# A change to a kernel

A Trainium2 kernel in raw Bass. Each change is traced through the code before it is run; then its result is given, and at the end why.

## The inputs

From the reference program:

~~~python
kernel_name = 'mk_adj_resnorm_d1_adj_r2_8d99d3'
~~~

The reference program's inputs, by name, type and shape:

~~~text
x: float32 [2048, 256]
adj: int32 [2048, 2048]
nodemask: int32 [2048]
L0_gnn_h_target: float32 [2048, 256]
L0_gnn_ln1_scale: float32 [256]
L0_gnn_ln1_bias: float32 [256]
L0_gnn_Wq: float32 [256, 256]
L0_gnn_bq: float32 [256]
L0_gnn_Wk: float32 [256, 256]
L0_gnn_bk: float32 [256]
L0_gnn_Wv: float32 [256, 256]
L0_gnn_bv: float32 [256]
L0_gnn_Wo: float32 [256, 256]
L0_gnn_bo: float32 [256]
L0_gnn_ln2_scale: float32 [256]
L0_gnn_ln2_bias: float32 [256]
L0_gnn_W1: float32 [256, 1024]
L0_gnn_W2: float32 [1024, 256]
~~~

## The kernel

This version passes the check below. Parts that the changes do not touch are left out, as marked.

~~~python
from contextlib import ExitStack
import concourse.bass as bass
from concourse import mybir
ALU = mybir.AluOpType
ACT = mybir.ActivationFunctionType
AX = mybir.AxisListType
F32 = mybir.dt.float32
F16 = mybir.dt.float16
BF16 = mybir.dt.bfloat16
I32 = mybir.dt.int32
U32 = mybir.dt.uint32
P = 128
EPS = 1e-5
NEG = -1e30
LOWEST = -3.0e38
ds = bass.ds
def graph_attention(nc, x, adj, nodemask, h_target, ln1_scale, ln1_bias, Wq, bq, Wk, bk, Wv, bv, Wo, bo,
                    ln2_scale, ln2_bias, W1, W2, out):
    N, D = x.shape
    H = 8
    HD = D // H
    DF = W1.shape[1]
    TILES = N // P
    DK = D // P
    FK = DF // P
    CH = 512
    CT = CH // P
    CHUNKS = N // CH
    Q_SCALE = 1.0 / float(HD) ** 0.5
    KV = 2 * D
# ... lines 31 to 34 left out
    ROOM = [P * sum(s >= d for s in SLOTS) for d in CLASSES]
    ORDER = list(range(TILES - 1, -1, -1))
    PICKS = 16
    EXT = 2 + PICKS
    COLS = sum(2 + s for s in SLOTS)
    col_of = [sum(2 + s for s in SLOTS[:i]) for i in range(TILES)]
# ... lines 41 to 46 left out
    KEY = 4096
    STEEP = 1.0e7
    CELLS = QUARTERS * UB
    AR = 6
    ER = 8
    COMPARED = [0, 1, 2, 3, 10, 14]
    TR = 13
    CR = 3
    YR = 2
    QR = 6
    OWN_RING = 8
    LEAD = 6
    EDGES_LEAD = 4
    RAMP = 0.35
    DIRECT = 4
    PIECE = 5
    RAMP_ROWS, STEP_ROWS = 3, 6.5
    RING = 52
    RING_BEGIN = 16
    KV_SLOTS = TILES
    WARM = 32
    HALF = N // 2
    HPG = 4
    GROUPS = H // HPG
    LR = 4
    DENSE_UNITS = TILES * H
    STAT_COLS = TILES * 7
    ctx = ExitStack()
    with ctx:
        def sb(name, shape, dt=F32):
            return ctx.enter_context(nc.sbuf_tensor(name, shape, dt))
        def sem(name):
            return ctx.enter_context(nc.semaphore(name))
        kv_dram = nc.dram_tensor("kv_scratch", (N + 1, KV), F32).ap()
# ... lines 81 to 84 left out
        minus_half = sb("minus_half", [P, 8])
# ... lines 86 to 89 left out
        numbers = sb("numbers", [P, P], I32)
        classes = sb("classes", [P, NCLS], I32)
        room = sb("room", [1, NCLS])
        target_number = sb("target_number", [P, CELLS], I32)
        node_i = sb("node_i", [TILES, P], I32)
        node_rows = sb("node_rows", [TILES, P])
        node = sb("node", [P, TILES])
        node_target = sb("node_target", [P, QUARTERS, UB], I32)
# ... lines 98 to 106 left out
        row_zero = sb("row_zero", [1, KV])
        bias_rows = sb("bias_rows", [P, KV], BF16)
        cand = sb("cand", [P, 2, SEGS * 8])
        cand_i = sb("cand_i", [P, SEGS * 8], I32)
        cand_source = sb("cand_source", [P, SEGS * 8], I32)
        ext = sb("ext", [P, CELLS, EXT])
        found = sb("found", [P, CELLS, PICKS])
        tally = sb("tally", [P, 2, CELLS])
        capped = sb("capped", [P, CELLS], I32)
# ... lines 116 to 119 left out
        rank_i = sb("rank_i", [P, CELLS], I32)
        rank_hi = sb("rank_hi", [P, CELLS], I32)
        rank_lo = sb("rank_lo", [P, CELLS], I32)
        places = sb("places", [P, COLS], U32)
        place_mask = sb("place_mask", [P, COLS])
        place_value = sb("place_value", [P, COLS])
        tally_row = sb("tally_row", [P, 1])
        crowded = sb("crowded", [1, NCLS])
        faults = sb("faults", [1, 2])
        edge_total = sb("edge_total", [1, 1])
        dense_flag = sb("dense_flag", [1, 1], I32)
        w1_sb = sb("w1_sb", [P, DK, DF])
        w2_sb = sb("w2_sb", [P, FK, D])
        wo_sb = sb("wo_sb", [P, DK, D])
        tab = sb("tab", [P, TR, TAB])
# ... lines 135 to 142 stand in the diff
        inverse = sb("inverse", [P, H])
        context = sb("context", [P, CR, D])
        ctx_t = sb("ctx_t", [P, 2, DK, P])
        h2 = sb("h2", [P, 2, D])
        h2_t = sb("h2_t", [P, 2, DK, P])
        gelu_t = sb("gelu_t", [P, 2, FK, P])
        y_sum = sb("y_sum", [P, 2, D])
        y_out = sb("y_out", [P, YR, D])
        stats_late = sb("stats_late", [P, 2, 6])
# ... lines 152 to 159 stand in the diff
        edges = arena[:, at:at + ER * N // 2].bitcast(BF16).rearrange("p (r n) -> p r n", r=ER)
        at += ER * N // 2
        row_number = arena[0:1, at - 2 * N:at].bitcast(I32).rearrange("p (r n) -> p r n", r=2)
        assert at <= RING_BEGIN * KV
        at = RING_BEGIN * KV
        adj_sb = [arena[:, at:at + N].bitcast(I32), w1_sb[:, :, :].rearrange("p k n -> p (k n)").bitcast(I32),
                  w2_sb[:, :, :].rearrange("p k n -> p (k n)").bitcast(I32), arena[:, at + N:at + 2 * N].bitcast(I32),
                  own_t[:, :, :, :].rearrange("p r k n -> p (r k n)").bitcast(I32),
                  gelu_t[:, :, :, :].rearrange("p r f n -> p (r f n)").bitcast(I32)]
        assert len(adj_sb) == AR
        at += 2 * N
        kv_out = arena[:, at:at + KV_SLOTS * KV].rearrange("p (r n) -> p r n", r=KV_SLOTS)
        at += KV_SLOTS * KV
# ... lines 173 to 180 left out
        bits = arena[:, at:at + UB * P].bitcast(I32).rearrange("p (b n) -> p b n", b=UB)
# ... lines 182 to 184 left out
        assert at <= RING * KV
# ... lines 186 to 189 left out
        wkv = tab_flat[:, at:at + DK * KV].rearrange("p (k n) -> p k n", k=DK)
        at += DK * KV
        bkv_bc = tab_flat[:, at:at + KV]
        at += KV
# ... lines 194 to 212 left out
        adj_tile = gelu_t[:, :, :, :].rearrange("p r f n -> p (r f n)").bitcast(I32)
        ctx_part = h2[:, :, :].rearrange("p r n -> p (r n)")
# ... lines 215 to 217 left out
        assert at <= RING * KV
# ... lines 219 to 234 left out
        wq_loaded = sem("wq_loaded")
        late_loaded = sem("late_loaded")
        bias_loaded = sem("bias_loaded")
        x_loaded = [sem(f"x_loaded{c}") for c in range(CHUNKS)]
        node_loaded = sem("node_loaded")
        target_loaded = sem("target_loaded")
        adj_loaded = [sem(f"adj_loaded{r}") for r in range(AR)]
        rows_copied = sem("rows_copied")
        const_step = sem("const_step")
        ident_ready = sem("ident_ready")
# ... lines 245 to 252 stand in the diff
        rstd_ready = sem("rstd_ready")
        normed = sem("normed")
        h_turned = sem("h_turned")
        h_copied = sem("h_copied")
        projected = sem("projected")
        kv_read = sem("kv_read")
        bias_step = sem("bias_step")
        bias_ready = sem("bias_ready")
        kv_saved = sem("kv_saved")
        own_turned = sem("own_turned")
# ... lines 263 to 291 left out
        gathered = [[sem(f"gathered{m}_{a}") for a, _ in pieces_of(m)] for m in range(TILES)]
# ... lines 293 to 295 left out
        score_step = sem("score_step")
        shifted = sem("shifted")
        exp_done = sem("exp_done")
        share_step = sem("share_step")
        weigh_step = sem("weigh_step")
        context_ready = sem("context_ready")
        ctxt_turned = sem("ctxt_turned")
        ctxt_copied = sem("ctxt_copied")
        attn_ready = sem("attn_ready")
        y_sum_ready = sem("y_sum_ready")
# ... lines 306 to 312 stand in the diff
        y_ready = sem("y_ready")
        h2_turned = sem("h2_turned")
        h2_copied = sem("h2_copied")
        hidden_ready = sem("hidden_ready")
        gelu_ready = sem("gelu_ready")
        ff_ready = sem("ff_ready")
        y_saved = [sem(f"y_saved{r}") for r in range(YR)]
        late_done = sem("late_done")
        rows_ready = sem("rows_ready")
        kt_turned = sem("kt_turned")
# ... lines 323 to 362 left out
        def wait_marked(eng, t):
            compared = sum(o <= t for o in COMPARED)
# ... lines 365 to 390 left out
        def steps_until(step):
            return RAMP * (min(step, -1) + EDGES_LEAD + 1) + max(step + 1, 0)
        all_work = sum(work_in(w) for w in stretches)
        edge_work, work_done = {}, 0.0
        for step in range(-LEAD, TILES + 1):
            target = all_work * min(1.0, steps_until(step) / steps_until(TILES - 3))
            edge_work[step] = []
            while step >= -EDGES_LEAD and stretches and (any(w[1] <= step + (3 if w[0] == VALUES else 4) for w in stretches) or
                                 work_done + work_in(stretches[0]) / 2 < target):
                work_done += work_in(stretches[0])
                edge_work[step].append(stretches.pop(0))
        first_use = {}
        for step, some in edge_work.items():
            for stage, m, a, _ in some:
                if stage == KEYS and a == 0:
                    first_use[m] = step
        own_work = {}
        for step in range(-LEAD, TILES + 1):
            done = sum(len(some) for some in own_work.values())
            own_work[step] = [m for m in range(done, TILES) if first_use[m] <= step + 2]
        own_next = len(own_work[-LEAD])
        rows_to_fetch = [(m, -1) for m in range(own_next)]
        for m in range(TILES):
            rows_to_fetch += [(m, j) for j in range(SLOTS[ORDER[m]])]
            for _ in range(2 if m == 0 else 1):
# ... lines 416 to 419 left out
        for step in range(-LEAD, TILES + 1):
            soon = ([(m, -1) for some in range(-LEAD, step + 2) for m in own_work.get(some, [])] +
                    [(m, b - 1) for some in range(-LEAD, step + 2) for stage, m, _, b in edge_work.get(some, []) if stage == KEYS])
            rows_by = max([rows_by + (RAMP_ROWS if step < 0 else STEP_ROWS)] + [rows_to_fetch.index(row) + 1 for row in soon])
            fetched_by[step] = min(len(rows_to_fetch), int(rows_by))
        stat_groups, group_at, column_of = [], {}, {}
        def add_group(key, some):
# ... lines 427 to 429 left out
            if some:
                group_at[key] = len(stat_groups)
                stat_groups.append((begin, len(column_of)))
        for lo in (0, TILES):
            if lo:
                for o in range(TILES, 2 * TILES):
                    add_group(("own", o), [("own", o)])
            for step in range(-LEAD, TILES + 1):
                some = [("own", own_of(lo + m)) for m in own_work[step]]
                if 0 <= step + 1 < TILES:
                    some.append(("res", lo + step + 1))
                if step > 0:
                    some.append(("y", lo + step - 1))
                add_group((lo, step), some)
        group_of = {row: g for g, (a, b) in enumerate(stat_groups) for row, c in column_of.items() if a <= c < b}
        assert len(column_of) == STAT_COLS
        def edge_rows(m):
            return kv_ring[:, ring_at[m]:ring_at[m] + SLOTS[ORDER[m]], :]
        def node_of(n):
            if n >= TILES:
                return node[:, n - TILES:n - TILES + 1]
            at = col_of[ORDER[n]] + 1
            return place_value[:, at:at + 1]
        @block.sync
        def _(sp):
            def load_x(c):
                sp.dma_start(tok[:, c, :, :], x.rearrange("(c t p) d -> p c t d", p=P, t=CT)[:, c, :, :]).then_inc(x_loaded[c], 16)
            def load_adj(t):
                if t >= AR:
# ... lines 459 to 482 left out
            for dst, a in ((bqo[:, 0:D], bq), (bqo[:, D:KV], bo)):
# ... lines 484 to 488 left out
            sp.dma_start(wq_sb[:, :, :], Wq.rearrange("(k p) n -> p k n", p=P)).then_inc(wq_loaded, 16)
# ... lines 490 to 502 left out
            with sp.Else():
# ... lines 504 to 506 left out
                sp.dma_start(v_all, kv_all[:, :, D:KV]).then_inc(rows_ready, 16)
# ... lines 508 to 541 left out
        def _(pool):
# ... lines 543 to 547 left out
            pool.memset(minus_half[:, :], -0.5).then_inc(ident_ready, 1)
            pool.wait_ge(ident_ready, 1)
            def rsqrt1(c):
                pool.wait_ge(var_ready, 2 * c + 2)
                pool.tensor_tensor(rstd[:, c, :], var_eps[:, c, :], minus_half[:, 0:CT], ALU.pow).then_inc(rstd_step, 1)
                pool.wait_ge(rstd_step, c + 1)
                pool.tensor_tensor(shift[:, c, :], minus_mean[:, c, :], rstd[:, c, :], ALU.mult).then_inc(rstd_ready, 1)
            def add_v(c):
                for t in range(CT * c, CT * (c + 1)):
                    pool.wait_ge(kv_read, t + 1)
                    if t > 0:
                        pool.wait_ge(v_added, t)
                        pool.tensor_tensor(v_total[:, :], v_total[:, :], kv_out[:, t, D:KV], ALU.add).then_inc(v_added, 1)
                    else:
                        pool.tensor_copy(v_total[:, :], kv_out[:, t, D:KV]).then_inc(v_added, 1)
# ... lines 563 to 597 left out
            pool.iota(target_number[:, :], pattern=[[CH, QUARTERS], [1, UB]], base=0,
                      channel_multiplier=UB).then_inc(const_step, 1)
            pool.memset(mean_ones[:, :], 1.0 / N).then_inc(const_step, 1)
            pool.memset(row_zero[:, :], 0.0).then_inc(const_step, 1)
            for k, places_of_class in enumerate(ROOM):
                pool.memset(room[:, k:k + 1], float(places_of_class)).then_inc(const_step, 1)
            pool.wait_ge(const_step, 13 + UB + NCLS)
            pool.sem_inc(const_ready, 1)
            add_v(1)
            add_v(2)
            add_v(3)
            pool.memset(bias_rows[:, :], 0.0).then_inc(bias_step, 1)
            pool.wait_ge(bias_loaded, 32)
# ... lines 611 to 621 stand in the diff
                i = ORDER[m]
                col = col_of[i] + (0 if j < 0 else 2 + j)
                at = bass.IndirectOffsetOnAxis(ap=places[:, col:col + 1], axis=0)
                if j < 0:
                    if m < DIRECT:
                        pool.indirect_dma_start(tab[:, m, 0:D], None, h_target[:, :], at).then_inc(own_gathered[m], 16)
                        return
                    if m == DIRECT:
                        pool.wait_ge(rows_copied, 32)
                    if m >= TR:
                        pool.wait_ge(y_sum_ready, m - TR + 1)
# ... lines 633 to 644 left out
            def fetch_x(m):
                col = col_of[ORDER[m]]
                at = bass.IndirectOffsetOnAxis(ap=places[:, col:col + 1], axis=0)
                pool.indirect_dma_start(tab[:, m, D:TAB], None, x[:, :], at).then_inc(x_gathered, 16)
            def fetch_dense(o):
                t, r = o % TILES, o % TR
                if o - TR < TILES:
                    pool.wait_ge(y_sum_ready, TILES)
                elif o - TR < 2 * TILES:
                    pool.wait_ge(own_turned, o - TR + 1)
# ... lines 655 to 665 stand in the diff
                    at = col_of[ORDER[n]]
                    pool.indirect_dma_start(out[:, :], bass.IndirectOffsetOnAxis(ap=places[:, at:at + 1], axis=0),
                                            y_out[:, n % YR, :], None).then_inc(y_saved[n % YR], 16)
                else:
                    t = n - TILES
                    pool.dma_start(out[t * P:(t + 1) * P, :], y_out[:, n % YR, :]).then_inc(y_saved[n % YR], 16)
            def finish(lo):
                hi = lo + TILES
                for s in range(lo - LEAD, hi + 1):
                    step = s - lo
                    begin = fetched_by[step - 1] if step > -LEAD else 0
                    middle = (begin + fetched_by[step]) // 2 if step > -LEAD else fetched_by[step]
                    if lo == 0:
                        for m, j in rows_to_fetch[begin:middle]:
                            fetch(m, j)
# ... lines 681 to 688 stand in the diff
                    if lo == 0 and 0 <= s + DIRECT - 1 < DIRECT:
                        fetch_x(s + DIRECT - 1)
                    if s > lo:
                        save(s - 1)
                for r in range(YR):
                    pool.wait_ge(y_saved[r], 16 * (hi // YR))
            pool.wait_ge(places_ready, 3)
            pool.wait_ge(v_added, TILES)
            finish(0)
            pool.sem_inc(late_done, 1)
            flag = read_flag(pool)
            with pool.If(flag == 0):
                pool.sem_inc(path_done, 1)
# ... lines 702 to 708 stand in the diff
        def _(pe):
            pe.wait_ge(ident_ready, 1)
            def turn_rows(c):
                pe.wait_ge(normed, CT * (c + 1))
                for half in range(2):
                    n = 2 * c + half
                    if n >= 2:
                        pe.wait_ge(h_copied, DK * (n - 1))
                    for k in range(DK):
                        for i in range(2):
# ... lines 719 to 754 left out
            for _ in range(WARM):
                pe.transpose(banks[7][:, 0:P], ident[:, :], ident[:, :])
            turn_rows(0)
            pe.wait_ge(node_ready, 1)
# ... lines 759 to 763 left out
            pe.wait_ge(node_ready, 2)
# ... lines 765 to 795 left out
                for k in range(DK):
                    mm = pe.transpose(ctxt_ps[:, k * P:(k + 1) * P], context[:, n % CR, k * P:(k + 1) * P], ident[:, :])
                mm.then_inc(ctxt_turned, 1)
            def turn_own(o):
                pe.wait_ge(own_normed, o + 1)
                if o > 0:
                    pe.wait_ge(query_ready, o)
                for k in range(DK):
                    mm = pe.transpose(own_ps[:, k * P:(k + 1) * P], tab[:, o % TR, k * P:(k + 1) * P], ident[:, :])
                mm.then_inc(own_turned, 1)
# ... lines 806 to 812 stand in the diff
                    mm = pe.matmul(own_ps[:, D:KV], own_t[:, o % OWN_RING, k, :], wq_sb[:, k, :], start=False, stop=(k == DK - 1))
                mm.then_inc(query_projected, 1)
            def project_out(n):
                if n == 0:
                    pe.wait_ge(late_loaded, 16 * N_LATE)
                if n > 0:
                    pe.wait_ge(h2_ready, n)
                pe.matmul(attn_ps[:, 0:D], ones_bf[:, :], bias_rows[:, D:KV], start=True, stop=False, skip_group_check=True)
                for k in range(DK):
                    pe.matmul(attn_ps[:, k * P:(k + 1) * P], own_t[:, own_of(n) % OWN_RING, k, :], ident[:, :], start=False,
# ... lines 823 to 828 left out
            def turn_h2(n):
# ... lines 830 to 832 left out
                for k in range(DK):
                    mm = pe.transpose(h2t_ps[:, k * P:(k + 1) * P], h2[:, n % 2, k * P:(k + 1) * P], ident[:, :])
# ... lines 835 to 995 left out
        def _(act):
            def normalise(c):
                act.wait_ge(rstd_ready, c + 1)
                for i in range(CT):
                    rows = tok[:, c, i, :]
                    act.activation(rows, rows, ACT.Identity, bias=shift[:, c, i:i + 1], scale=rstd[:, c, i:i + 1]).then_inc(normed, 1)
            def copy_turned(c):
                if c >= 2:
                    act.wait_ge(projected, CT * (c - 1))
                for half in range(2):
                    act.wait_ge(h_turned, 2 * c + half + 1)
                    for k in range(DK):
                        act.activation(h_t[:, c % 2, k, half * 2 * P:(half + 1) * 2 * P],
                                       turn_ps[half][:, 2 * k * P:2 * (k + 1) * P], ACT.Identity,
                                       bias=ln1_col[:, 1, k:k + 1], scale=ln1_col[:, 0, k:k + 1]).then_inc(h_copied, 1)
            def find_edges(t):
# ... lines 1012 to 1015 left out
                act.activation(edges[:, t % ER, :], adj_sb[t % AR], ACT.Relu, bias=1.0, scale=-STEEP,
                               accum_out=tally[:, 0, t:t + 1]).then_inc(edges_ready, 1)
            def count(t):
# ... lines 1019 to 1021 left out
                act.activation(no_use, edges[:, t % ER, :], ACT.Identity, bias=0.0, scale=1.0,
                               accum_out=tally[:, 0, t:t + 1]).then_inc(counted, 1)
            for dst, a in ((wkv[:, :, 0:D], Wk), (wkv[:, :, D:KV], Wv)):
                act.dma_start(dst, a.rearrange("(k p) n -> p k n", p=P)).then_inc(wkv_loaded, 16)
            for dst, a in ((bkv_bc[:, 0:D], bk), (bkv_bc[:, D:KV], bv)):
                act.dma_start(dst, a.partition_broadcast(P)).then_inc(bkv_loaded, 16)
            act.wait_ge(ident_ready, 1)
            act.activation(top[:, 0:CT], minus_half[:, 0:CT], ACT.Identity)
# ... lines 1030 to 1055 left out
            act.copy(row_zero[:, D:KV], mean_ps[0:1, 0:D]).then_inc(mean_copied, 1)
# ... lines 1057 to 1066 left out
                    act.copy(ctx_t[:, n % 2, :, :], q_t[:, :, t * P:(t + 1) * P]).then_inc(ctxt_copied, 1)
            def copy_contexts(n, lo, hi):
                if lo <= n < hi:
                    copy_context(n)
            def exponential(m):
                act.wait_ge(shifted, m + 1)
                part = logits[:, m % 3, 0:SLOTS[ORDER[m]], :]
                act.activation(part, part, ACT.Exp).then_inc(exp_done, 1)
            def gelu(n, half):
                act.wait_ge(hidden_ready, 2 * n + half + 1)
                if n >= 2:
# ... lines 1078 to 1083 stand in the diff
                rows = tab[:, o % TR, 0:D]
                act.activation(rows, rows, ACT.Identity, bias=shift_late[:, at:at + 1],
                               scale=rstd_late[:, at:at + 1]).then_inc(own_normed, 1)
            def copy_own(o):
                act.wait_ge(own_turned, o + 1)
                if o >= OWN_RING:
                    last = o - OWN_RING
                    if last < TILES:
                        act.wait_ge(attn_ready, last + 1)
                    elif last >= 2 * TILES:
                        act.wait_ge(attn_ready, last - TILES + 1)
                    else:
                        act.wait_ge(query_projected, last + 1)
                for k in range(DK):
                    act.activation(own_t[:, o % OWN_RING, k, :], own_ps[:, k * P:(k + 1) * P], ACT.Identity,
                                   bias=ln1_col[:, 1, k:k + 1], scale=ln1_col[:, 0, k:k + 1]).then_inc(own_copied, 1)
            def copy_query(o):
# ... lines 1101 to 1103 left out
                elif TILES + QR <= o < 2 * TILES:
                    act.wait_ge(query_saved, 16 * (o - QR - TILES + 1))
                act.copy(query[:, o % QR, :], own_ps[:, D:KV]).then_inc(query_ready, 1)
            def normalise_res(n):
# ... lines 1108 to 1111 left out
                act.activation(h2[:, n % 2, :], attn_ps[:, 0:D], ACT.Identity, bias=shift_late[:, at:at + 1],
                               scale=rstd_late[:, at:at + 1]).then_inc(h2_ready, 1)
            def normalise_y(n):
# ... lines 1115 to 1118 left out
                act.activation(y_out[:, n % YR, :], y_sum[:, n % 2, :], ACT.Identity, bias=shift_late[:, at:at + 1],
                               scale=rstd_late[:, at:at + 1]).then_inc(y_ready, 1)
            def copy_h2(n):
# ... lines 1122 to 1124 left out
                for k in range(DK):
                    act.activation(h2_t[:, n % 2, k, :], h2t_ps[:, k * P:(k + 1) * P], ACT.Identity,
                                   bias=ln2_col[:, 1, k:k + 1], scale=ln2_col[:, 0, k:k + 1]).then_inc(h2_copied, 1)
            def finish(lo):
                hi = lo + TILES
                for s in range(lo - LEAD, hi + 1):
                    own_now = [own_of(lo + m) for m in own_work[s - lo - 1]] if s > lo - LEAD else []
                    for o in own_now[:1]:
                        copy_own(o)
                    if lo <= s < hi:
# ... lines 1135 to 1140 stand in the diff
                                exponential(m)
                    if s < lo:
# ... lines 1143 to 1148 stand in the diff
                        for o in own_now[:1]:
                            copy_query(o)
                    if s > lo:
                        normalise_y(s - 1)
                    if lo <= s + 1 < hi:
                        copy_h2(s + 1)
                    for o in own_now[1:]:
                        copy_own(o)
                        copy_query(o)
                    for m in own_work[s - lo]:
                        normalise_own(own_of(lo + m))
                act.wait_ge(y_ready, hi)
            finish(0)
            act.sem_inc(late_done, 1)
            flag = read_flag(act)
            with act.If(flag == 0):
# ... lines 1165 to 1170 stand in the diff
                for s in range(2):
                    for t in range(TILES):
                        for k in range(DK):
                            act.wait_ge(kt_turned, (s * TILES + t) * DK + k + 1)
                            act.copy((kt_all if s == 0 else q_t)[:, k, t * P:(t + 1) * P],
                                     banks[k][:, 0:P]).then_inc(kt_copied, 1)
                def dense_exponential(t, h, first):
                    act.wait_ge(negmax_ready, t * H + h + 1)
                    if not first and h % HPG == 0:
                        act.wait_ge(ctx_ready, GROUPS * (t - 1) + h // HPG + 1)
                    act.activation(dense_logits[:, h % LR, :], dense_logits[:, h % LR, :], ACT.Exp, bias=negmax[:, h:h + 1],
                                   scale=1.0, accum_out=sums[:, h:h + 1]).then_inc(probs_ready, 1)
# ... lines 1183 to 1220 left out
        def _(dve):
            dve.wait_ge(ident_ready, 1)
            def unit_stats(c):
# ... lines 1224 to 1230 left out
                dve.tensor_scalar(var_eps[:, c, :], moments[:, c, :, 1], EPS, None, ALU.add).then_inc(var_ready, 1)
                dve.tensor_scalar(minus_mean[:, c, :], moments[:, c, :, 0], -1.0, None, ALU.mult).then_inc(var_ready, 1)
            def add_bias(c, some):
                for i in some:
                    t = CT * c + i
                    dve.wait_ge(projected, t + 1)
                    dve.scalar_tensor_tensor(out=kv_out[:, t, :], in0=proj_ps[i % 2], scalar=node[:, t:t + 1],
                                             in1=bkv_bc, op0=ALU.mult, op1=ALU.add).then_inc(kv_read, 1)
            def compare(t):
                dve.wait_ge(adj_loaded[t % AR], 16 * (t // AR + 1))
                edges_free(dve, t)
                dve.tensor_scalar(edges[:, t % ER, :], adj_sb[t % AR], 0.0, None, ALU.is_equal).then_inc(edges_compared, 1)
# ... lines 1243 to 1249 left out
            def split_keys(q):
# ... lines 1251 to 1259 left out
                dve.tensor_tensor(vals[:, :, :], bits[:, :, :],
                                  cand_source[:, :].rearrange("p (a n) -> p a n", a=1).to_broadcast([P, UB, SEGS * 8]),
                                  ALU.mult).then_inc(pick_step, 1)
            def list_edges(q):
                base = PER_LIST * q + 3 + UB
                dve.wait_ge(pick_step, base)
                for b in range(UB):
                    dve.max(ext[:, UB * q + b, 2:10], vals[:, b, :]).then_inc(pick_step, 1)
                for b in range(UB):
                    dve.wait_ge(pick_step, base + b + 1)
                    dve.match_replace(vals[:, b, :], ext[:, UB * q + b, 2:10], vals[:, b, :], 0.0).then_inc(pick_step, 1)
                for b in range(UB):
                    dve.wait_ge(pick_step, base + UB + b + 1)
                    dve.max(ext[:, UB * q + b, 10:18], vals[:, b, :]).then_inc(pick_step, 1)
# ... lines 1274 to 1278 left out
            dve.tensor_scalar(node_rows[:, :], node_i[:, :], 1.0, None, ALU.is_equal).then_inc(node_ready, 1)
# ... lines 1280 to 1282 left out
            dve.tensor_copy(node[:, :], banks[7][:, 0:TILES]).then_inc(node_ready, 1)
            compare(1)
            dve.wait_ge(node_ready, 2)
# ... lines 1286 to 1297 left out
            add_bias(2, range(2))
            pick_all(1)
            add_bias(2, range(2, CT))
            split_keys(1)
            list_edges(1)
            compare(10)
            add_bias(3, range(2))
            pick_all(2)
            add_bias(3, range(2, CT))
            compare(14)
# ... lines 1308 to 1321 stand in the diff
            dve.tensor_scalar(found[:, :, :], lists, 0.0, None, ALU.is_gt).then_inc(pick_step, 1)
            dve.wait_ge(pick_step, listed + 1)
            dve.tensor_reduce(tally[:, 1, :], found[:, :, :], AX.X, ALU.add).then_inc(pick_step, 1)
            dve.wait_ge(pick_step, listed + 2)
            dve.tensor_scalar(capped[:, :], tally[:, 1, :], float(CLASSES[0]), float(CLASSES[-1]), ALU.min,
                              ALU.max).then_inc(pick_step, 1)
            dve.wait_ge(pick_step, listed + 3)
            dve.tensor_tensor(in_class[:, :, :],
                              capped[:, :].rearrange("p (a c) -> p a c", a=1).to_broadcast([P, NCLS, CELLS]),
                              classes[:, :].rearrange("p (k a) -> p k a", a=1).to_broadcast([P, NCLS, CELLS]),
                              ALU.is_equal).then_inc(classed, 1)
# ... lines 1333 to 1335 left out
            dve.tensor_tensor(ranks[:, :, :].rearrange("p k c -> p (k c)"), rank_ps[:, 0:P],
                              in_class[:, :, :].rearrange("p k c -> p (k c)"), ALU.mult).then_inc(pick_step, 1)
# ... lines 1338 to 1341 left out
            dve.tensor_reduce(rank[:, :], ranks[:, :, :].rearrange("p k c -> p c k"), AX.X, ALU.add).then_inc(pick_step, 1)
# ... lines 1343 to 1348 left out
            dve.tensor_tensor(hi_hot[:, :, :],
                              rank_hi[:, :].rearrange("p (c a) -> p c a", a=1).to_broadcast([P, CELLS, TILES]),
                              numbers[:, 0:TILES].rearrange("p (a n) -> p a n", a=1).to_broadcast([P, CELLS, TILES]),
                              ALU.is_equal).then_inc(pick_step, 1)
            def spread_class(first, tiles):
                wide = 2 + SLOTS[first]
                dst = spread[:, :, col_of[first]:col_of[first] + tiles * wide].rearrange("p c (g j) -> p c g j", g=tiles)
                dve.tensor_tensor(
                    dst, ext[:, :, 0:wide].rearrange("p c (a j) -> p c a j", a=1).to_broadcast([P, CELLS, tiles, wide]),
                    hi_hot[:, :, first:first + tiles].rearrange("p c (g a) -> p c g a", a=1).to_broadcast(
                        [P, CELLS, tiles, wide]), ALU.mult).then_inc(spread_ready, 1)
# ... lines 1360 to 1362 left out
            for g in range(CELLS // QT):
                some = slice(QT * g, QT * (g + 1))
                dve.tensor_tensor(lo_hot[:, some, :],
                                  rank_lo[:, some].rearrange("p (c a) -> p c a", a=1).to_broadcast([P, QT, P]),
                                  numbers[:, :].rearrange("p (a n) -> p a n", a=1).to_broadcast([P, QT, P]),
                                  ALU.is_equal).then_inc(lo_ready, 1)
            dve.wait_ge(placed, 1)
            dve.tensor_scalar(places[:, :], place_ps[:, 0:COLS], float(N), None, ALU.min).then_inc(places_ready, 1)
            dve.tensor_scalar(place_mask[:, :], place_ps[:, 0:COLS], 0.0, NEG, ALU.is_equal, ALU.mult).then_inc(places_ready, 1)
            dve.tensor_copy(place_value[:, :], place_ps[:, 0:COLS]).then_inc(places_ready, 1)
            dve.wait_ge(places_ready, 3)
            def sum_tally():
                wait_marked(dve, TILES - 1)
                dve.wait_ge(counted, len(COMPARED))
                dve.tensor_reduce(tally_row[:, :], tally[:, :, :], AX.XY, ALU.add).then_inc(tally_ready, 1)
                dve.tensor_reduce(faults[:, 0:1], crowded[:, 0:NCLS - 1], AX.X, ALU.max).then_inc(pick_step, 1)
            def set_flag():
                base = listed + 10
                dve.wait_ge(tally_turned, 1)
                dve.tensor_reduce(edge_total[:, :], tally_ps[0:1, 0:P], AX.X, ALU.add).then_inc(pick_step, 1)
# ... lines 1383 to 1387 left out
            def weigh_keys(m, a, b):
                nonlocal scored
# ... lines 1390 to 1396 left out
                dve.tensor_tensor(keys, keys, asked, ALU.mult).then_inc(score_step, 1)
                dve.wait_ge(score_step, scored + 1)
                dve.tensor_reduce(logits[:, r, a:b, :], keys.rearrange("p j (h d) -> p j h d", h=H), AX.X,
                                  ALU.add).then_inc(score_step, 1)
# ... lines 1401 to 1407 left out
                dve.tensor_tensor(rest, rest, place_mask[:, col:col + edge - 1].rearrange("p (j a) -> p j a", a=1).to_broadcast(
                    [P, edge - 1, H]), ALU.add).then_inc(score_step, 1)
# ... lines 1410 to 1412 left out
                dve.tensor_tensor(part, part, top[:, :].rearrange("p (a h) -> p a h", a=1).to_broadcast([P, edge, H]),
                                  ALU.subtract).then_inc(shifted, 1)
                scored += 2
            def share(m):
# ... lines 1417 to 1419 left out
                dve.tensor_reduce(total[:, :], part.rearrange("p j h -> p h j"), AX.X, ALU.add).then_inc(share_step, 1)
# ... lines 1421 to 1423 left out
                dve.tensor_tensor(part, part, inverse[:, :].rearrange("p (a h) -> p a h", a=1).to_broadcast([P, edge, H]),
                                  ALU.mult).then_inc(share_step, 1)
            def weigh_values(m, a, b):
                nonlocal weighed
# ... lines 1428 to 1431 left out
                values = edge_rows(m)[:, a:b, D:KV]
                by_head = values.rearrange("p j (h d) -> p j h d", h=H)
                part = logits[:, m % 3, a:b, :].rearrange("p j (h a) -> p j h a", a=1).to_broadcast([P, b - a, H, HD])
                dve.tensor_tensor(by_head, by_head, part, ALU.mult).then_inc(weigh_step, 1)
                weighed += 1
                left = b - a
                while left > (2 if b - a == edge else 1):
                    half = left // 2
                    dve.wait_ge(weigh_step, weighed)
                    dve.tensor_tensor(values[:, 0:half, :], values[:, 0:half, :], values[:, left - half:left, :],
                                      ALU.add).then_inc(weigh_step, 1)
# ... lines 1443 to 1447 left out
                before = edge_rows(m)[:, 0, D:KV]
                other = values[:, 1, :] if a == 0 else values[:, 0, :]
                if b < edge:
                    dve.tensor_tensor(before, before, other, ALU.add).then_inc(weigh_step, 1)
                    weighed += 1
                else:
                    if m >= CR:
                        dve.wait_ge(ctxt_turned, m - CR + 1)
                    dve.tensor_tensor(context[:, m % CR, :], before, other, ALU.add).then_inc(context_ready, 1)
            def weigh_edges(some):
                for stage, m, a, b in some:
                    if stage == KEYS:
                        weigh_keys(m, a, b)
                    else:
                        weigh_values(m, a, b)
            def add_x(n):
                dve.wait_ge(ff_ready, n + 1)
                if n == 0:
                    dve.wait_ge(x_gathered, 16 * DIRECT)
                if n >= 2:
                    dve.wait_ge(y_ready, n - 1)
                dve.scalar_tensor_tensor(out=y_sum[:, n % 2, :], in0=ff_ps[:, 0:D], scalar=node_of(n),
                                         in1=tab_of(n)[:, D:TAB], op0=ALU.mult, op1=ALU.add).then_inc(y_sum_ready, 1)
# ... lines 1471 to 1476 left out
            def take_stats(key, own, n_res, n_y):
                nonlocal stats_taken
                g = group_at[key]
                a, b = stat_groups[g]
                begin = stats_taken
                rows = []
                for i, o in enumerate(own):
                    wait_own(o)
                    rows.append((stats_own[:, i, :], column_of["own", o]))
                    dve.bn_stats(stats_own[:, i, :], tab[:, o % TR, 0:D]).then_inc(stats_done, 1)
                if n_y is not None:
                    dve.wait_ge(y_sum_ready, n_y + 1)
                    rows.append((stats_late[:, 1, :], column_of["y", n_y]))
                    dve.bn_stats(stats_late[:, 1, :], y_sum[:, n_y % 2, :]).then_inc(stats_done, 1)
                if n_res is not None:
                    dve.wait_ge(attn_ready, n_res + 1)
                    rows.append((stats_late[:, 0, :], column_of["res", n_res]))
                    dve.bn_stats(stats_late[:, 0, :], attn_ps[:, 0:D]).then_inc(stats_done, 1)
                for i, (found_stats, column) in enumerate(rows):
                    dve.wait_ge(stats_done, begin + i + 1)
                    dve.bn_aggr(moments_late[:, column, :], found_stats).then_inc(moments_done, 1)
                stats_taken += len(rows)
                dve.wait_ge(moments_done, stats_taken)
                dve.tensor_scalar(var_late[:, a:b], moments_late[:, a:b, 1], EPS, None, ALU.add).then_inc(centred, 1)
# ... lines 1501 to 1507 stand in the diff
                hi = lo + TILES
                for s in range(lo - LEAD, hi + 1):
                    edges_now = edge_work[s - lo] if lo == 0 else []
                    early = 0 if s < lo else len(edges_now) // 2
                    middle = len(edges_now) // 2 if s < lo else len(edges_now)
                    key = (lo, s - lo)
                    weigh_edges(edges_now[:early])
                    if lo == 0 and s == -EDGES_LEAD:
                        sum_tally()
                    if lo == 0 and s == 1 - EDGES_LEAD:
                        set_flag()
                    if s > lo:
                        add_x(s - 1)
                    if key in group_at:
                        take_stats(key, [own_of(lo + m) for m in own_work[s - lo]],
                                   s + 1 if lo <= s + 1 < hi else None, s - 1 if s > lo else None)
                    weigh_edges(edges_now[early:middle])
                    if key in group_at:
                        make_shift(key)
# ... lines 1527 to 1533 stand in the diff
            with dve.If(flag == 0):
                dve.sem_inc(path_done, 1)
            with dve.Else():
                def make_mask(t, first):
                    dve.wait_ge(adj_again, 16 * (t + 1))
                    if not first:
                        dve.wait_ge(masked, 2 * t * H)
                    dve.tensor_scalar(mask_sb, adj_tile, 0.0, NEG, ALU.is_equal, ALU.mult).then_inc(mask_ready, 1)
                    dve.wait_ge(mask_ready, t + 1)
                def mask_half(t, h, half, free):
# ... lines 1544 to 1550 left out
                    dve.tensor_tensor_reduce(dense_logits[:, h % LR, half * HALF:(half + 1) * HALF], score[half][:, :],
                                             mask_sb[:, half * HALF:(half + 1) * HALF], 1.0, start, ALU.add, ALU.max,
                                             rowmax[:, h, half:half + 1]).then_inc(masked, 1)
                def negate(t, h):
                    dve.wait_ge(masked, 2 * (t * H + h) + 2)
                    dve.tensor_scalar(negmax[:, h:h + 1], rowmax[:, h, 1:2], -1.0, None, ALU.mult).then_inc(negmax_ready, 1)
# ... lines 1557 to 1563 left out
                def normalise(n, g, saved):
# ... lines 1565 to 1567 left out
                    dve.tensor_reduce(ctx_sum[:, :, :], back_ps[:, :].rearrange("p (h j d) -> p h d j", h=HPG, j=HPG), AX.X,
                                      ALU.add).then_inc(ctx_step, 1)
                    dve.reciprocal(recip[:, :], sums[:, g * HPG:(g + 1) * HPG]).then_inc(ctx_step, 1)
                    dve.wait_ge(ctx_step, 2 * n + 2)
                    for i in range(HPG):
                        last = dve.tensor_scalar(ctx_norm[:, (g * HPG + i) * HD:(g * HPG + i + 1) * HD], ctx_sum[:, i, :],
                                                 recip[:, i:i + 1], None, ALU.mult)
# ... lines 1575 to 1595 left out
                for o in range(TILES, 2 * TILES):
                    take_stats(("own", o), [o], None, None)
                    make_shift(("own", o))
# ... lines 1599 to 1631 left out
~~~

## The check

Each version is built for the chip and then run in the instruction-level simulator with its race detector on. The run must end, and the outputs must be finite and agree with the reference within bounds. A version can fail by a data race, a semaphore race, a deadlock, NaN or inf, wrong values, a read of memory that it has not written, or a refusal by the build. The simulator fills memory that was never written with NaN and refuses most reads of bytes that still belong to an earlier tile.

## Change 1, to the kernel above

~~~diff
--- before.py
+++ after.py
@@ -135,8 +135,6 @@
         wq_sb = sb("wq_sb", [P, DK, D])
         own_t = sb("own_t", [P, OWN_RING, DK, P])
         query = sb("query", [P, QR, D])
-        bqo = sb("bqo", [1, KV])
-        bias_part = sb("bias_part", [1, KV], BF16)
         logits = sb("logits", [P, 3, SLOTS[0], H])
         top = sb("top", [P, H])
         total = sb("total", [P, H])
@@ -152,8 +150,13 @@
         stats_own = sb("stats_own", [P, 4, 6])
         moments_late = sb("moments_late", [P, STAT_COLS, 2])
         var_late = sb("var_late", [P, STAT_COLS])
+        log_late = sb("log_late", [P, STAT_COLS])
+        rough_late = sb("rough_late", [P, STAT_COLS])
+        product_late = sb("product_late", [P, STAT_COLS])
         rstd_late = sb("rstd_late", [P, STAT_COLS])
         shift_late = sb("shift_late", [P, STAT_COLS])
+        bqo = h2[0:1, :, :].rearrange("p r n -> p (r n)")
+        bias_part = y_sum[0:1, 0, :].bitcast(BF16)
         no_use = query[:, :, :].rearrange("p r n -> p (r n)")[:, 0:N // 2].bitcast(BF16)
         arena = sb("arena", [P, RING * KV])
         at = 0
@@ -245,8 +248,6 @@
         const_ready = sem("const_ready")
         node_turned = sem("node_turned")
         node_ready = sem("node_ready")
-        wq_ready = sem("wq_ready")
-        small_ready = sem("small_ready")
         stat_step = sem("stat_step")
         var_ready = sem("var_ready")
         rstd_step = sem("rstd_step")
@@ -306,7 +307,9 @@
         stats_done = sem("stats_done")
         moments_done = sem("moments_done")
         centred = sem("centred")
-        rstd_late_ready = sem("rstd_late_ready")
+        log_ready = sem("log_ready")
+        rough_ready = sem("rough_ready")
+        newton_step = sem("newton_step")
         shift_late_ready = sem("shift_late_ready")
         own_normed = sem("own_normed")
         h2_ready = sem("h2_ready")
@@ -611,11 +614,11 @@
             pool.tensor_scalar(bqo[:, 0:D], bqo[:, 0:D], Q_SCALE, None, ALU.mult).then_inc(bias_step, 1)
             for w in range(3):
                 pool.wait_ge(bias_step, 2 + 3 * w)
-                pool.tensor_copy(bias_part[:, :], bqo[:, :]).then_inc(bias_step, 1)
+                pool.tensor_copy(bias_part, bqo).then_inc(bias_step, 1)
                 pool.wait_ge(bias_step, 3 + 3 * w)
-                pool.tensor_tensor(bqo[:, :], bqo[:, :], bias_part[:, :], ALU.subtract).then_inc(bias_step, 1)
+                pool.tensor_tensor(bqo, bqo, bias_part, ALU.subtract).then_inc(bias_step, 1)
                 pool.wait_ge(bias_step, 4 + 3 * w)
-                pool.tensor_copy(bias_rows[32 * w:32 * w + 1, :], bias_part[:, :]).then_inc(bias_step, 1)
+                pool.tensor_copy(bias_rows[32 * w:32 * w + 1, :], bias_part).then_inc(bias_step, 1)
             pool.wait_ge(bias_step, 11)
             pool.sem_inc(bias_ready, 1)
             def fetch(m, j):
@@ -655,11 +658,6 @@
                 else:
                     pool.wait_ge(y_sum_ready, o - TR - TILES + 1)
                 pool.dma_start(tab[:, r, :], tab_dram[t * P:(t + 1) * P, :]).then_inc(rows_loaded[o % OWN_RING], 16)
-            def rsqrt_group(key):
-                g = group_at[key]
-                a, b = stat_groups[g]
-                pool.wait_ge(centred, g + 1)
-                pool.tensor_tensor(rstd_late[:, a:b], var_late[:, a:b], minus_half[:, 0:b - a], ALU.pow).then_inc(rstd_late_ready, 1)
             def save(n):
                 pool.wait_ge(y_ready, n + 1)
                 if n < TILES:
@@ -681,8 +679,6 @@
                     else:
                         for m in own_work[step]:
                             fetch_dense(own_of(lo + m))
-                    if (lo, step) in group_at:
-                        rsqrt_group((lo, step))
                     if lo == 0:
                         for m, j in rows_to_fetch[middle:fetched_by[step]]:
                             fetch(m, j)
@@ -702,7 +698,6 @@
             with pool.Else():
                 for o in range(TILES, 2 * TILES):
                     fetch_dense(o)
-                    rsqrt_group(("own", o))
                 finish(TILES)
                 pool.sem_inc(path_done, 1)
         @block.tensor
@@ -806,7 +801,7 @@
             def project_query(o):
                 if o == 0:
                     pe.wait_ge(bias_ready, 2)
-                    pe.wait_ge(wq_ready, 1)
+                    pe.wait_ge(node_ready, 5)
                 pe.wait_ge(own_copied, DK * (o + 1))
                 pe.matmul(own_ps[:, D:KV], ones_bf[:, :], bias_rows[:, 0:D], start=True, stop=False)
                 for k in range(DK):
@@ -1078,6 +1073,13 @@
                     act.wait_ge(ff_ready, n - 1)
                 act.activation(gelu_t[:, n % 2, 4 * half:4 * half + 4, :].rearrange("p a b -> p (a b)"),
                                hid_ps[(2 * n + half) % 3], ACT.Gelu_apprx_tanh).then_inc(gelu_ready, 1)
+            def estimate_rsqrt(key):
+                g = group_at[key]
+                a, b = stat_groups[g]
+                act.wait_ge(centred, g + 1)
+                act.activation(log_late[:, a:b], var_late[:, a:b], ACT.Ln).then_inc(log_ready, 1)
+                act.wait_ge(log_ready, g + 1)
+                act.activation(rough_late[:, a:b], log_late[:, a:b], ACT.Exp, bias=0.0, scale=-0.5).then_inc(rough_ready, 1)
             def normalise_own(o):
                 act.wait_ge(shift_late_ready, group_of["own", o] + 1)
                 at = column_of["own", o]
@@ -1135,6 +1137,8 @@
                         copy_contexts(s + 2, lo, hi)
                         gelu(s, 0)
                         gelu(s, 1)
+                    if s < lo and (lo, s - lo) in group_at:
+                        estimate_rsqrt((lo, s - lo))
                     if lo == 0:
                         for stage, m, _, b in edge_work[s]:
                             if stage == KEYS and b == SLOTS[ORDER[m]]:
@@ -1143,6 +1147,8 @@
                         for o in own_now[:1]:
                             copy_query(o)
                         copy_contexts(s + 2, lo, hi)
+                    elif (lo, s - lo) in group_at:
+                        estimate_rsqrt((lo, s - lo))
                     if lo <= s + 1 < hi:
                         normalise_res(s + 1)
                     if s >= lo:
@@ -1165,6 +1171,7 @@
                 act.sem_inc(path_done, 1)
             with act.Else():
                 for o in range(TILES, 2 * TILES):
+                    estimate_rsqrt(("own", o))
                     normalise_own(o)
                     copy_own(o)
                     copy_query(o)
@@ -1308,14 +1315,14 @@
             split_keys(2)
             list_edges(2)
             dve.wait_ge(const_ready, 6)
-            dve.tensor_copy(ext[:, :, 0], target_number[:, :]).then_inc(small_ready, 1)
+            dve.tensor_copy(ext[:, :, 0], target_number[:, :]).then_inc(node_ready, 1)
             dve.wait_ge(target_loaded, 16)
             dve.tensor_scalar(ext[:, :, 1], node_target[:, :, :].rearrange("p q b -> p (q b)"), 1.0, None,
-                              ALU.is_equal).then_inc(small_ready, 1)
+                              ALU.is_equal).then_inc(node_ready, 1)
             pick_all(QUARTERS - 1)
             split_keys(QUARTERS - 1)
             list_edges(QUARTERS - 1)
-            dve.wait_ge(small_ready, 2)
+            dve.wait_ge(node_ready, 4)
             listed = PER_LIST * QUARTERS
             lists = ext[:, :, 2:EXT]
             dve.wait_ge(pick_step, listed)
@@ -1501,7 +1508,15 @@
             def make_shift(key):
                 g = group_at[key]
                 a, b = stat_groups[g]
-                dve.wait_ge(rstd_late_ready, g + 1)
+                dve.wait_ge(rough_ready, g + 1)
+                dve.tensor_tensor(product_late[:, a:b], rough_late[:, a:b], rough_late[:, a:b], ALU.mult).then_inc(newton_step, 1)
+                dve.wait_ge(newton_step, 3 * g + 1)
+                dve.scalar_tensor_tensor(out=product_late[:, a:b], in0=product_late[:, a:b], scalar=-0.5, in1=var_late[:, a:b],
+                                         op0=ALU.mult, op1=ALU.mult).then_inc(newton_step, 1)
+                dve.wait_ge(newton_step, 3 * g + 2)
+                dve.scalar_tensor_tensor(out=rstd_late[:, a:b], in0=product_late[:, a:b], scalar=1.5, in1=rough_late[:, a:b],
+                                         op0=ALU.add, op1=ALU.mult).then_inc(newton_step, 1)
+                dve.wait_ge(newton_step, 3 * g + 3)
                 dve.scalar_tensor_tensor(out=shift_late[:, a:b], in0=moments_late[:, a:b, 0], scalar=-1.0,
                                          in1=rstd_late[:, a:b], op0=ALU.mult, op1=ALU.mult).then_inc(shift_late_ready, 1)
             def finish(lo):
@@ -1527,7 +1542,7 @@
                     weigh_edges(edges_now[middle:])
                 dve.wait_ge(shift_late_ready, group_of["y", hi - 1] + 1)
             dve.wait_ge(wq_loaded, 16)
-            dve.tensor_scalar(wq_sb[:, :, :], wq_sb[:, :, :], Q_SCALE, None, ALU.mult).then_inc(wq_ready, 1)
+            dve.tensor_scalar(wq_sb[:, :, :], wq_sb[:, :, :], Q_SCALE, None, ALU.mult).then_inc(node_ready, 1)
             finish(0)
             dve.sem_inc(late_done, 1)
             flag = read_flag(dve)
~~~

### Trace

1. The diff, hunk by hunk.
- `bqo` and `bias_part` lose their own tensors.
- `log_late`, `rough_late` and `product_late` are added. `bqo` becomes a view of partition 0 of `h2`, and `bias_part` a BF16 view of `y_sum[0:1, 0, :]`.
- `wq_ready`, `small_ready` and `rstd_late_ready` go; `log_ready`, `rough_ready` and `newton_step` come.
- Pool's bias split takes the views directly.
- `rsqrt_group` and its two calls leave Pool.
- PE waits `node_ready, 5` before the first query projection.
- ACT gains `estimate_rsqrt`, called per group in `finish` and in the dense own loop.
- DVE's `ext` writes and the `wq_sb` scaling now increment `node_ready`; the `small_ready, 2` wait becomes `node_ready, 4`.
- `make_shift` runs a Newton step.

2. Shapes. The `adj_sb` views must each hold N elements. CHUNKS is four (`add_v(3)`), so N = 2048 and TILES = 16. `own_t` holds 8·DK·128 = 2048, so DK = 2, D = 256 and KV = 512. `h2[0:1]` flattens to 512 fp32, which is `bqo`. `y_sum[0:1,0,:]` is 256 fp32, or 512 BF16, which is `bias_part`. Both are SBUF and legal for Pool. Bytes per partition: 2048 + 1024 freed, 3·112·4 = 1344 added. Space shrinks. Semaphores go down three and up three.

3. Who else touches those bytes? Pool's counts on `bias_step` are memset 1, scale 2, then 3,4,5, 6,7,8, 9,10,11. The waits 2+3w, 3+3w, 4+3w match, and 11 precedes `sem_inc(bias_ready, 1)`. The first printed write of `h2` is `normalise_res(0)`. It waits for a shift whose statistics wait `attn_ready, 1`, and on PE that projection reads an `own_t` slot and context that follow queries, while `project_query(0)` waits `bias_ready, 2`. `y_sum` is first written in `add_x(0)`, after `ff_ready`. Both come after Pool's last read. Left-out alias lines could place another early tenant there; nothing printed does.

4. Can merged `node_ready` values be met by the wrong increment? DVE does all the printed ones in order: `node_rows` 1, `node` 2, `ext[..0]` 3, `ext[..1]` 4, `wq_sb` 5. PE's waits for 1 and 2 keep their meaning, DVE's wait for 4 covers both `ext` columns, and PE's 5 covers the weights. The increments all come from one FIFO engine, so the order is fixed. It closes.

5. Arithmetic. ACT gives log(v), then exp(-0.5·log v) = y. DVE forms y·y, then (y·y·-0.5)·v, then (that + 1.5)·y, the Newton step for v^-0.5. The variance has EPS added, so Ln sees a positive number. The Trainium skill's "ScalarE: Activation LUTs" puts Exp some hundreds of ULP off; the Newton step squares that relative error away. Operands are fp32 SBUF. Ln and Exp have `log_ready, g+1` between them. DVE's steps wait 3g+1, 3g+2 and 3g+3, so no same-engine read is left to program order.

6. Group order. `stat_groups` is built as steps -6..16, then own 16..31, then steps again. ACT's `if s < lo` call and the `elif` attached to the second `if s < lo` cover each s exactly once. The own loop follows after the branch. The g+1 counts therefore agree: first g = 0 waits log 1 and rough 1, a later g waits g+1.

7. Does the new DVE wait on ACT make a cycle? For s < 0, DVE does `take_stats`, half the edges, then `make_shift`. ACT does `copy_own` for the previous step's row, then the estimate, before any exponential. The estimate needs only `centred`, which DVE has already issued. For s ≥ 0, ACT first does gelu(s), then exponentials. Those need `shifted` from this step's keys, and `middle = len(edges_now)` puts every edge piece before `make_shift`. `copy_contexts(s+2)` needs tile s+2, whose values must be done by step s-1 under `w[1] <= step + 3`.

8. Could keys in step s need a query copied after the estimate? ACT copies the queries of `own_work[s-1]` after it. That set has first use s+1, because anything with first use ≤ s was in `own_work[s-2]`. At s = -4 the rows of `own_work[-6]` were copied at step -5. PE's hidden work for gelu(s) cannot need ACT results later than gelu(s), since ACT issues gelu first in the kernel before the change too, and that version passes. DVE has no edge work after `make_shift` at s ≥ 0. No cycle.

9. Removed Pool waits on `centred`. They also throttled Pool's loads. In the sparse path, rows m and m+8 may share a ring semaphore (the lines are left out). Row 12 is queued behind the edge rows of eleven tiles, and Pool passes `save` calls, each waiting `y_ready`, which follows DVE statistics of earlier steps. Row 4's statistics fall no later than step -2. Rows 13 and up wait `y_sum_ready`. The order appears to hold.

10. In the dense branch, `fetch_dense(o)` for o = 16..28 waits only `y_sum_ready, 16`, already met. o = 16 and o = 24 both increment `rows_loaded[0]`. Formerly `rsqrt_group(("own", 16))` held Pool until DVE had consumed row 16. Now both DMAs can be in flight, and "DMA: Bandwidth & Descriptors" warns that two in-flight DMAs on one semaphore let a wait for 16 pass on mixed increments. That is a genuine weakness, a semaphore race, but only where `flag` is non-zero. The tab slots, 3 and 11, differ.

11. Is that branch run? `flag == 0` takes the sparse end, and the design lists at most 16 neighbours per node, with dense as a fallback for crowded nodes. The input generator is not printed. A sparse adjacency would leave the branch idle in a simulated run.

12. Weighing. Sparse path: counts, order, arithmetic and space all close. The riskiest new access there is the `h2` view for `bqo`, closed by `pool.wait_ge(bias_step, 11)` before `bias_ready`. The dense loop's shared `rows_loaded` is the one fault found, a semaphore race if the inputs take that branch. The forecast is a pass, with that reservation.

Verdict before the run: it passes the check (chance of passing: 70 in 100).

### Result

The version failed with a semaphore race.

~~~text
SemaphoreRace: Pool (I-510) increments semaphore 185:own_gathered0 from 16 to 32 and is not ordered after DVE (I-6681)'s wait for it >= 16, which can be met by Pool (I-417) (incremented it to 16) and also by this update: on hardware the wait may pass after either.
~~~

## Trying a fix

The message names DVE's wait for `own_gathered0` to reach 16, Pool's I-417, which raised it to 16, and Pool's I-510, which raises it to 32. The two are likely own rows 0 and 8: the slot choice is left out, but `OWN_RING` is 8. Issuing on one queue does not order the second completion after the first, or after DVE's wait. Formerly `rsqrt_group` held Pool at `pool.wait_ge(centred, g + 1)`, which DVE raises only after reading that group's rows. Removing its calls removed this back edge. A repair must order reuse of the semaphore after DVE's wait. Keeping only the `centred` waits at the old places does so whatever the hidden indexing. The dense loop needs it too, for `rows_loaded`. The power stays off Pool.

~~~diff
--- before.py
+++ after.py
@@ -680,4 +680,6 @@
                         for m in own_work[step]:
                             fetch_dense(own_of(lo + m))
+                    if (lo, step) in group_at:
+                        pool.wait_ge(centred, group_at[(lo, step)] + 1)
                     if lo == 0:
                         for m, j in rows_to_fetch[middle:fetched_by[step]]:
@@ -699,4 +701,5 @@
                 for o in range(TILES, 2 * TILES):
                     fetch_dense(o)
+                    pool.wait_ge(centred, group_at[("own", o)] + 1)
                 finish(TILES)
                 pool.sem_inc(path_done, 1)
~~~

DVE's wait for row 0 precedes its group's `centred`, and Pool again reads that count before it issues later rows, so the reported increment falls after the wait. Counts are the old `g + 1`, and no memory or semaphore is added. The risk is a cycle: DVE's next group now needs ACT's estimate, which may sit behind hidden PE work. The printed fetch order runs ahead of use, so a pass is likely; an alias of `h2` or `y_sum` could still surface. Chance of passing: 82 in 100.

The patched version passed the check.

The run bears out the missing order; that the later gather is row 8 remains a guess at left-out lines. The patched version was not run on a chip. The patch cures the fault but adds more order than needed: Pool stops at each group and, in the dense loop, at each row. A wait in `fetch` at row reuse would be narrower. No run tested the dense hunk alone, and nothing printed shows that the dense branch ran. The try's sentence "A repair must order reuse of the semaphore after DVE's wait" is too strict: an order after the completion of the gather that the wait counted would also do.

## Why change 1 failed

The rule comes from the race message and the semaphore's count: an increment that a wait did not count, but that could also meet it, must be ordered after that wait, or after the increments that the wait counted. Issue by the same engine gives neither, because a DMA increments on completion. Before the change the wait inside `rsqrt_group` gave the first order, although it stood there for the variance.

On a chip the DMA page makes mixed completions a real hazard if both gathers are in flight. With so many Pool instructions between them, whether row 0 can still be unfinished is not run and unclear.

The trace in hindsight. Step 9 went wrong. It saw that the removed `centred` waits "also throttled Pool's loads" and that rows m and m+8 may share a semaphore, then closed with "The order appears to hold". It examined row 12 and rows from 13 up, but on its own reading the first reuse is row 8.

It also leaned on `save`. The printed loop runs `save(s - 1)` only for `s > lo`, after both fetch halves of the step, so `save` gives no `y_ready` edge until the end of step 1. Row 8 likely sits behind fewer tiles than the eleven given for row 12, since own rows are queued between the edge rows; part of that loop is left out. Nor did "Row 4's statistics fall no later than step -2" order Pool after anything once its wait on those statistics was gone.

Step 10 reasoned correctly about the same removed wait, but only in the dense loop; the patched version puts the wait back there too. Step 12 carried the error of step 9 on: it said that order closes on the sparse path and called the dense loop's `rows_loaded` the one fault found.

To carry over. When a change removes a wait together with the computation it served, list each semaphore that the waiting engine increments afterwards, and for each reuse find another edge that orders it after the consumer's earlier wait, or after the increments which that wait counted. Check that edge's position against the fetch in issue order.
